# A change to a kernel

A Trainium2 kernel in raw Bass. Each change is traced through the code before it is run; then its result is given, and at the end why.

## The inputs

From the reference program:

~~~python
kernel_name = 'mk_xattn_ffn_d1_seqx_r4_c7e211'
~~~

The reference program's inputs, by name, type and shape:

~~~text
x: float32 [4, 512, 1024]
ctx_4096: float32 [4, 64, 1024]
L0_xattn_Wq: float32 [1536, 1024]
L0_xattn_Wk: float32 [384, 1024]
L0_xattn_Wv: float32 [384, 1024]
L0_xattn_Wo: float32 [1024, 1536]
L0_ffn_w_gate: float32 [2752, 1024]
L0_ffn_w_up: float32 [2752, 1024]
L0_ffn_w_down: float32 [1024, 2752]
~~~

## The kernel

This version passes the check below. Parts that the changes do not touch are left out, as marked.

~~~python
from contextlib import ExitStack
import concourse.bass as bass
from concourse import mybir
ALU = mybir.AluOpType
ACT = mybir.ActivationFunctionType
F32 = mybir.dt.float32
F16 = mybir.dt.float16
BF16 = mybir.dt.bfloat16
AX = mybir.AxisListType
P = 128
B = 4
T = 512
C = 64
S = T + C
D = 1024
KD = D // P
HD = 96
KV = 4
G = 4
H = KV * G
TT = T // P
ST = TT + 1
QC = 3
EPS = 1e-5
W_UP = 2.0 ** 6
O_UP = 2.0 ** 4
SCALE = float(HD) ** -0.5
NG = 3
NS = 4
EV = 16
I = 2752
# ... lines 32 to 35 left out
IC = -(-I // P)
I_LAST = I - (IC - 1) * P
QMAX = 127.0
S_MIN = 1e-8
MAGIC = 1.5 * 2.0 ** 23
TILES = B * TT
UNIT_STEPS = list(range(GU)) + [GU + 1, GU + 3]
NUNIT = GU + DN
def unit_shape(n):
# ... lines 45 to 58 stand in the diff
    return [("WO", kv, t, h) for t in range(TT) for h in range(2)]
# ... lines 60 to 81 stand in the diff
STAGE = stage_plan()
NW = len(STAGE)
def attention_phase(nc, x, ctxT, wqT, wkT, wvT, woT, w_gu, w_dn, x2, inv_d, gu_q, dn_q, s_d):
    uses = bank_plan()
    at = {u: i for i, u in enumerate(uses)}
    NU = len(uses)
    with ExitStack() as ctx:
        def sb(name, shape, dt):
            return ctx.enter_context(nc.sbuf_tensor(name, shape, dt))
# ... lines 91 to 94 left out
        ident = sb("ident", [P, P], F32)
        minus_half = sb("minus_half", [P, TT], F32)
        ident_b = sb("ident_b", [P, P], BF16)
        x_acc = sb("x_acc", [P, TT, D], F32)
        xc = sb("xc", [P, 2, D], F32)
        stats = sb("stats", [P, TT, 2, 6], F32)
        mean_var = sb("mean_var", [P, TT, 2], F32)
        var_eps = sb("var_eps", [P, TT], F32)
        rstd = sb("rstd", [P, TT], F32)
        xnT_hi = sb("xnT_hi", [P, KD, S], F16)
# ... lines 105 to 114 stand in the diff
        wv_lo = sb("wv_lo", [P, 3072], F16)
        q_hi = sb("q_hi", [P, 2, G, T], F16)
        q_lo = sb("q_lo", [P, 2, G, T], F16)
        k_hi = sb("k_hi", [P, KV, S], F16)
        k_lo = sb("k_lo", [P, KV, S], F16)
        v_sb = sb("v_sb", [P, ST, KV, HD + 1], F32)
        p_sb = sb("p_sb", [P, 2, ST, T], F32)
# ... lines 122 to 128 stand in the diff
        w_int = sb("w_int", [P, I], BF16)
        w_t = sb("w_t", [P, IC * P], BF16)
        w_amax = sb("w_amax", [P, 1], F32)
        w_inv = sb("w_inv", [P, 1], F32)
        s_now = sb("s_now", [P, NUNIT], F32)
        mx_parts = sb("mx_parts", [P, TT, G, 2], F32)
        mx = sb("mx", [P, TT, G], F32)
        m_row = sb("m_row", [P, T], F16)
        ps_g = [psum(f"ps_g{i}", [P, 512], F32) for i in range(NG)]
        ps_s = [psum(f"ps_s{i}", [P, 512], F32) for i in range(NS)]
        ps_o = psum("ps_o", [P, 512], F32)
        consts = sem("consts")
        dconsts = sem("dconsts")
        x_in = [sem(f"x_in{i}") for i in range(2)]
        acc_in = sem("acc_in")
        ctx_in_s = sem("ctx_in_s")
        w_in_s = sem("w_in_s")
        w_up = sem("w_up")
        w_out = sem("w_out")
# ... lines 148 to 151 left out
        ln_st = sem("ln_st")
        ln_pow = sem("ln_pow")
        ln_y = sem("ln_y")
        g_done = sem("g_done")
        s_done = sem("s_done")
        p_done = sem("p_done")
        pv_done = sem("pv_done")
        raw_done = sem("raw_done")
        ev_hi = sem("ev_hi")
        ev_lo = sem("ev_lo")
        ctx_hi = sem("ctx_hi")
        ctx_lo = sem("ctx_lo")
        v_done = sem("v_done")
        sum_in = sem("sum_in")
        inv_done = sem("inv_done")
        inv_out = sem("inv_out")
        inv_in = sem("inv_in")
        o_mul = sem("o_mul")
        o_hi_s = sem("o_hi_s")
        o_lo_s = sem("o_lo_s")
        mx_red = sem("mx_red")
        mx_done = sem("mx_done")
        m_neg = sem("m_neg")
# ... lines 175 to 177 left out
        reader = {"T": ev_lo, "K": ev_lo, "Q": ev_lo, "V": v_done, "M": mx_red, "MT": m_neg, "W": w_copied,
                  "WO": acc_done}
        split_kinds = ("T", "K", "Q")
        def kind_uses(kind):
            same = split_kinds if kind in split_kinds else (kind,)
            return [u for u in uses if u[0] in same]
        place = {u: kind_uses(u[0]).index(u) for u in uses}
# ... lines 185 to 196 stand in the diff
                sp.wait_ge(w_out, b * NW + (NW0 + n))
                if STAGE[n][0] == "w":
                    u = STAGE[n][1]
                    rows, cols = unit_shape(u)
                    src = (w_gu[bass.ds(b * (2 * QI) + u * P, rows), :] if u < GU
                           else w_dn[bass.ds(b * (DN * P) + (u - GU) * P, P), :])
                    sp.dma_start(w_in[0:rows, 0:cols], src).then_inc(w_in_s, EV)
                else:
                    kind, k = STAGE[n]
                    sp.dma_start(w_in[:], (wqT if kind == "q" else woT)[k]).then_inc(w_in_s, EV)
            def store_tile(b, u):
                blocks = -(-unit_shape(u)[1] // P)
                last = ("W", u, unit_banks(u) - 1)
# ... lines 210 to 257 stand in the diff
                    if ("MT", j // G + 1) in extra_uses(j):
                        place_maxima(b, j // G + 1)
                sp.dma_start(s_d[bass.ds(b, 1)].rearrange("o p n -> (o p) n"), s_now[:]).then_inc(s_stored, EV)
                for t in range(TT):
                    sp.wait_ge(acc_done, b * NACC + (place[("WO", KV - 1, t, 1)] + 2))
                    sp.dma_start(x2[bass.ds(b * T + t * P, P), :], x_acc[:, t, :]).then_inc(out_s, EV)
# ... lines 264 to 269 stand in the diff
            nc.gpsimd.memset(ident[:], 1.0).then_inc(consts, 1)
            pool.wait_ge(consts, 2)
            nc.gpsimd.affine_select(out=ident[:], in_=ident[:], pattern=[[-1, P]], compare_op=ALU.is_equal,
# ... lines 273 to 308 stand in the diff
                ws = [slice(c * KV * HD + k * HD, c * KV * HD + (k + 1) * HD) for c in range(KD)]
                three(o, [(wk_hi[:, w], wk_lo[:, w], xnT_hi[:, c, s], xnT_lo[:, c, s])
                          for c, w in enumerate(ws)]).then_inc(g_done, 1)
            def v_proj(b, s):
                rows = P if s < TT else C
                o = claim(b, ("V", s))[0:rows, 0:KV * HD]
                t = slice(s * P, s * P + rows)
                ws = [slice(c * KV * HD, (c + 1) * KV * HD) for c in range(KD)]
# ... lines 317 to 332 stand in the diff
                                          start=True, stop=True)
                else:
                    for i in range(TT):
                        mm = nc.tensor.matmul(o[:, i * C:(i + 1) * C], q_hi[0:HD, kv % 2, g, i * P:(i + 1) * P],
                                              k_hi[0:HD, kv, T:S], start=True, stop=True)
                mm.then_inc(g_done, 1)
            def max_rows(b, kv):
                o = claim(b, ("MT", kv))
                pe.wait_ge(mx_done, b * KV + (kv + 1))
# ... lines 342 to 370 stand in the diff
                if g == 0:
                    pe.wait_ge(w_out, b * NW + (NW0 + 1 + STAGE.index(("w", u))))
                for c in range(8 * g, min(8 * g + 8, -(-cols // P))):
                    w = min(P, cols - c * P)
                    at_c = (c - 8 * g) * P
                    mm = nc.tensor.transpose(o[0:w, at_c:at_c + rows], w_int[0:rows, c * P:c * P + w],
                                             ident_b[0:rows, 0:rows])
                mm.then_inc(g_done, 1)
            def out_proj(b, kv, t, h):
                if t == 0 and h == 0:
                    pe.wait_ge(o_lo_s, b * H + (kv + 1) * G)
                    pe.wait_ge(w_out, b * NW + (NW0 + 1 + STAGE.index(("o", kv))))
# ... lines 383 to 416 stand in the diff
        q_pieces = {q: [(q, slice(0, HD), slice(0, HD)), (G - 1, slice(HD, P), slice(32 * q, 32 * q + 32))]
                    for q in range(QC)}
        def head_rows(t_sb, kv, g):
            return t_sb[0:HD, kv % 2, g, :] if g < QC else t_sb[HD:P, kv % 2, :, :]
        def tmp_rows(g):
            return o_tmp[0:HD, 0, :] if g < QC else o_tmp[HD:P, :, :]
        @block.scalar
        def _(act):
            DOWN = 1.0 / W_UP
            def w_split(hi, b, n):
                act.wait_ge(w_in_s, b * (NW * EV) + n * EV)
                nc.scalar.activation(hi, w_in[:], ACT.Copy, scale=W_UP).then_inc(w_up, 1)
            def query_hi(b, kv, q):
# ... lines 430 to 447 stand in the diff
                w = w_in[0:rows, 0:cols]
                nc.scalar.activation(w, w, ACT.Copy, bias=MAGIC, scale=w_inv[0:rows, :]).then_inc(w_up, 1)
            def weights_out(b, u, g):
                rows, cols = unit_shape(u)
                filled(act, b, ("W", u, g))
                if g == 0:
# ... lines 454 to 460 stand in the diff
                if full < blocks:
# ... lines 462 to 470 stand in the diff
                    nc.scalar.activation(p_sb[0:rows, j % 2, t, :], ps_s[i % NS][0:rows, :], ACT.Exp,
# ... lines 472 to 534 stand in the diff
            def w_split(hi, lo, b, n):
# ... lines 536 to 546 stand in the diff
                dve.nop(nofuse=True)
# ... lines 548 to 576 stand in the diff
                    nc.vector.tensor_reduce(mx[:], mx_parts[:], AX.X, ALU.max).then_inc(mx_done, 1)
            def invert(b, j):
                dve.wait_ge(sum_in, b * (H * EV) + (j + 1) * EV)
                nc.vector.reciprocal(inv_col[:], sum_col[:]).then_inc(inv_done, 1)
# ... lines 581 to 591 stand in the diff
                s = s_now[0:rows, u:u + 1]
                first = b * (3 * NUNIT) + 3 * u
                dve.wait_ge(w_in_s, b * (NW * EV) + (NW0 + 1 + STAGE.index(("w", u))) * EV)
                nc.vector.tensor_reduce(w_amax[0:rows, :], w_in[0:rows, 0:cols], AX.X, ALU.max,
                                        apply_absolute_value=True).then_inc(w_small, 1)
                dve.wait_ge(w_small, first + 1)
                if u == 0:
                    dve.wait_ge(s_stored, b * EV + EV)
                nc.vector.tensor_scalar(s, w_amax[0:rows, :], 1.0 / QMAX, S_MIN, ALU.mult, ALU.max).then_inc(w_small, 1)
                dve.wait_ge(w_small, first + 2)
                nc.vector.reciprocal(w_inv[0:rows, :], s).then_inc(w_small, 1)
            def round_off(b, u):
                rows, cols = unit_shape(u)
                dve.wait_ge(w_up, b * NW + (NW0 + 1 + STAGE.index(("w", u))))
                nc.vector.tensor_scalar(w_int[0:rows, 0:cols], w_in[0:rows, 0:cols], MAGIC, None,
                                        ALU.subtract).then_inc(w_out, 1)
            def out_lo(b, j):
                kv, g = j // G, j % G
# ... lines 610 to 678 stand in the diff
    NUSE = QU * B
    TAIL = QI - 512
    with ExitStack() as ctx:
        def sb(name, shape, dt):
            return ctx.enter_context(nc.sbuf_tensor(name, shape, dt))
# ... lines 684 to 688 left out
        ident = sb("ident_h", [P, P], BF16)
        minus_half = sb("minus_half2", [P, 1], F32)
# ... lines 691 to 706 left out
        var_eps = sb("var_eps2", [P, 1], F32)
        rstd = sb("rstd2", [P, 1], F32)
# ... lines 709 to 792 left out
            def power(t):
                pool.wait_ge(x_small, t * NX + 4)
                nc.gpsimd.tensor_tensor(rstd[:], var_eps[:], minus_half[:], ALU.pow).then_inc(x_pow, 1)
# ... lines 796 to 1047 left out
    rows = [[kv * G * HD + (c * HD + i if i < HD else 3 * HD + 32 * c + i - HD) for c in range(QC) for i in range(P)]
            for kv in range(KV)]
# ... lines 1050 to 1069 left out
~~~

## The check

Each version is built for the chip and then run in the instruction-level simulator with its race detector on. The run must end, and the outputs must be finite and agree with the reference within bounds. A version can fail by a data race, a semaphore race, a deadlock, NaN or inf, wrong values, a read of memory that it has not written, or a refusal by the build. The simulator fills memory that was never written with NaN and refuses most reads of bytes that still belong to an earlier tile.

## Change 1, to the kernel above

~~~diff
--- before.py
+++ after.py
@@ -45,14 +45,29 @@
     return (P if n < GU - 1 else GU_LAST, D) if n < GU else (P, I)
 def unit_banks(n):
     return -(-unit_shape(n)[1] // 1024)
+T_STEPS = (9, 10, 11, 12)
+Q0_STEP = 13
+STEPS = H + 3
+PRO = [("T", t, h) for t in range(TT) for h in range(2)] + [("Q", 0, c) for c in range(QC)]
+NPRO = len(PRO)
+def opening():
+    kv_uses = [("K", k, h) for k in range(KV) for h in range(2)] + [("V", s) for s in range(ST)]
+    maxima = [("M", 0, g, t) for g in range(G) for t in range(ST)]
+    uses = kv_uses[:2]
+    for i, u in enumerate(kv_uses[2:]):
+        uses += [u] + maxima[3 * i:3 * i + 3]
+        if u == ("V", 2):
+            uses.append(("MT", 0))
+    return uses
+def max_uses(j):
+    kv, g = j // G, j % G
+    if g in (1, 2) and kv + 1 < KV:
+        return [("M", kv + 1, 2 * (g - 1) + i, t) for i in range(2) for t in range(ST)]
+    return []
 def bank_plan():
-    uses = [("T", t, h) for t in range(TT) for h in range(2)]
-    uses += [("K", k, h) for k in range(KV) for h in range(2)]
-    uses += [("V", s) for s in range(ST)]
-    uses += [("Q", 0, c) for c in range(QC)]
-    uses += [("M", 0, g, t) for g in range(G) for t in range(ST)] + [("MT", 0)]
-    for j in range(H + 2):
-        uses += extra_uses(j)
+    uses = opening()
+    for j in range(STEPS):
+        uses += max_uses(j) + extra_uses(j)
     uses += wo_uses(KV - 1)
     return uses
 def wo_uses(kv):
@@ -60,22 +75,24 @@
 def extra_uses(j):
     kv, g = j // G, j % G
     uses = [("W", n, i) for n, at_step in enumerate(UNIT_STEPS) if at_step == j - 1 for i in range(unit_banks(n))]
-    if kv >= KV:
-        return uses
     if g == 0 and kv + 1 < KV:
         uses += [("Q", kv + 1, c) for c in range(QC)]
-    if g in (1, 2) and kv + 1 < KV:
-        uses += [("M", kv + 1, 2 * (g - 1) + i, t) for i in range(2) for t in range(ST)]
-        if g == 2:
-            uses.append(("MT", kv + 1))
-    if g == 2 and kv >= 1:
+    if g == 3 and kv in (1, 2):
         uses += wo_uses(kv - 1)
+    if j in (H, H + 1):
+        uses += wo_uses(KV - 2)[(j - H) * TT:(j - H + 1) * TT]
+    if j in T_STEPS:
+        uses += [("T", T_STEPS.index(j), h) for h in range(2)]
+    if j == Q0_STEP:
+        uses += [("Q", 0, c) for c in range(QC)]
+    if g == 2 and kv + 1 < KV:
+        uses.append(("MT", kv + 1))
     return uses
-SPLITS = [("q", 1, -1), ("q", 2, 1), ("o", 0, 3), ("q", 3, 5), ("o", 1, 7), ("q", 0, 9), ("o", 2, 11), ("o", 3, 15)]
-NW0 = 3
+SPLITS = [("q", 2, 2), ("o", 0, 3), ("q", 3, 6), ("o", 1, 7), ("q", 0, 10), ("o", 2, 11), ("q", 1, 14), ("o", 3, 15)]
+NW0 = 4
 def stage_plan():
     plan = []
-    for j in range(-1, H):
+    for j in range(H):
         plan += [s[:2] for s in SPLITS if s[2] == j]
         plan += [("w", n) for n, at_step in enumerate(UNIT_STEPS) if at_step == j]
     return plan
@@ -105,10 +122,10 @@
         xnT_lo = sb("xnT_lo", [P, KD, S], F16)
         ctx_in = sb("ctx_in", [P, KD, C], F32)
         w_in = sb("w_in", [P, 3072], F32)
-        wq_hi = sb("wq_hi", [P, 2, 3072], F16)
-        wq_lo = sb("wq_lo", [P, 2, 3072], F16)
-        wo_hi = sb("wo_hi", [P, 3072], F16)
-        wo_lo = sb("wo_lo", [P, 3072], F16)
+        wq_hi = sb("wq_hi", [P, 3072], F16)
+        wq_lo = sb("wq_lo", [P, 3072], F16)
+        wo_hi = sb("wo_hi", [P, 2, 3072], F16)
+        wo_lo = sb("wo_lo", [P, 2, 3072], F16)
         wk_hi = sb("wk_hi", [P, 3072], F16)
         wk_lo = sb("wk_lo", [P, 3072], F16)
         wv_hi = sb("wv_hi", [P, 3072], F16)
@@ -122,7 +139,7 @@
         o_hi = sb("o_hi", [P, 2, QC, T], F16)
         o_lo = sb("o_lo", [P, 2, QC, T], F16)
         o_tmp = sb("o_tmp", [P, QC, T], F32)
-        o_raw = sb("o_raw", [P, T], F32)
+        o_raw = sb("o_raw", [P, 2, T], F32)
         sum_col = sb("sum_col", [P, TT], F32)
         inv_col = sb("inv_col", [P, TT], F32)
         inv_sum = sb("inv_sum", [P, T], F32)
@@ -185,12 +202,16 @@
         count = {kind: len(kind_uses(kind)) for kind in reader}
         NEV, NACC, NM = count["T"], count["WO"], count["M"]
         block = ctx.enter_context(nc.Block())
-        def bank(u):
-            return ps_g[at[u] % NG]
+        def bank(b, u):
+            return ps_g[(PRO.index(u) if b is None else at[u]) % NG]
         def filled(eng, b, u):
-            eng.wait_ge(g_done, b * NU + (at[u] + 2))
+            eng.wait_ge(g_done, PRO.index(u) + 1 if b is None else b * NU + (NPRO + at[u] + 1))
+        def split_no(b, u):
+            return PRO.index(u) + 1 if b is None else b * NEV + (NPRO + place[u] + 1)
+        def tile_no(b, t):
+            return t if b is None else b * TT + (TT + t)
         def split_to(kind, k):
-            return (wq_hi[:, k % 2, :], wq_lo[:, k % 2, :]) if kind == "q" else (wo_hi[:], wo_lo[:])
+            return (wq_hi[:], wq_lo[:]) if kind == "q" else (wo_hi[:, k % 2, :], wo_lo[:, k % 2, :])
         @block.sync
         def _(sp):
             def load_stage(b, n):
@@ -210,48 +231,61 @@
                 sp.wait_ge(w_copied, b * count["W"] + (place[last] + 1))
                 dst = gu_q[bass.ds(b * GU + u, 1)] if u < GU else dn_q[bass.ds(b * DN + (u - GU), 1)]
                 sp.dma_start(dst.rearrange("o p c -> (o p) c"), w_t[:, 0:blocks * P]).then_inc(w_stored, EV)
+            def load_tokens(b, t):
+                if t >= 2:
+                    filled(sp, b, ("T", t - 2, 1))
+                elif b is not None:
+                    sp.wait_ge(g_done, b * NU + NPRO)
+                row = t * P if b is None else ((b + 1) % B) * T + t * P
+                sp.dma_start(xc[:, t % 2, :], x[bass.ds(row, P), :]).then_inc(x_in[t % 2], EV)
             def place_maxima(b, kv):
                 sp.wait_ge(m_neg, b * KV + (kv + 1))
                 sp.dma_start(q_hi[HD:HD + 1, kv % 2, :, :], m_row[0:G, :]).then_inc(m_in, EV)
-            def invert_sums(b, j):
+            def sums_to_columns(b, j):
                 sp.wait_ge(raw_done, b * H + (j + 2))
-                sp.dma_start(sum_col[:], o_raw[HD:HD + 1, :]).then_inc(sum_in, EV)
+                sp.dma_start(sum_col[:], o_raw[HD:HD + 1, j % 2, :]).then_inc(sum_in, EV)
+            def inverses_to_all(b, j):
                 sp.wait_ge(inv_done, b * H + (j + 1))
                 sp.dma_start(inv_d[j], inv_col[:]).then_inc(inv_out, EV)
                 sp.wait_ge(inv_out, b * (H * EV) + (j + 1) * EV)
-                sp.wait_ge(o_mul, b * H + (j + 1))
+                sp.wait_ge(o_mul, b * H + (j + 2))
                 sp.dma_start(inv_sum[0:HD, :], inv_d[j].rearrange("p i -> (p i)").partition_broadcast(HD)).then_inc(
                     inv_in, EV)
             sp.sem_inc(out_s, EV)
             sp.sem_inc(w_stored, EV)
             sp.sem_inc(s_stored, EV)
-            for n, w in enumerate((wkT, wvT, wqT[0])):
-                if n:
-                    sp.wait_ge(w_out, n)
+            load_tokens(None, 0)
+            load_tokens(None, 1)
+            sp.dma_start(w_in[:], wqT[0]).then_inc(w_in_s, EV)
+            sp.dma_start(ctx_in[:], ctxT[0]).then_inc(ctx_in_s, EV)
+            load_tokens(None, 2)
+            load_tokens(None, 3)
+            for n, w in enumerate((wkT, wvT, wqT[1])):
+                sp.wait_ge(w_out, n + 1)
                 sp.dma_start(w_in[:], w).then_inc(w_in_s, EV)
             with sp.Fori(0, B) as b:
-                for t in range(TT):
-                    if t < 2:
-                        sp.wait_ge(g_done, b * NU + 1)
-                    else:
-                        filled(sp, b, ("T", t - 2, 1))
-                    sp.dma_start(xc[:, t % 2, :], x[bass.ds(b * T + t * P, P), :]).then_inc(x_in[t % 2], EV)
-                    if t == 1:
-                        sp.wait_ge(ctx_lo, b + 1)
-                        sp.dma_start(ctx_in[:], ctxT[bass.ds(b, 1)].rearrange("o p k c -> (o p) k c")).then_inc(
-                            ctx_in_s, EV)
-                load_stage(b, 0)
+                place_maxima(b, 0)
                 sp.wait_ge(out_s, b * (EV * TT) + EV)
                 sp.dma_start(x_acc[:], x[bass.ds(b * T, T), :].rearrange("(t p) d -> p t d", p=P)).then_inc(
                     acc_in, EV)
-                place_maxima(b, 0)
-                staged = 1
-                for j in range(H + 1):
+                staged = 0
+                for j in range(STEPS - 1):
+                    if j >= 2:
+                        inverses_to_all(b, j - 2)
                     for _ in [s for s in SPLITS if s[2] == j] + [u for u in UNIT_STEPS if u == j]:
                         load_stage(b, staged)
                         staged += 1
-                    if j:
-                        invert_sums(b, j - 1)
+                    if j == T_STEPS[0] - 2:
+                        load_tokens(b, 0)
+                        load_tokens(b, 1)
+                        sp.wait_ge(ctx_lo, b + 1)
+                        sp.dma_start(ctx_in[:], ctxT[bass.ds((b + 1) % B, 1)].rearrange("o p k c -> (o p) k c")).then_inc(
+                            ctx_in_s, EV)
+                    for t in (2, 3):
+                        if j == T_STEPS[t - 2] + 1:
+                            load_tokens(b, t)
+                    if 1 <= j <= H:
+                        sums_to_columns(b, j - 1)
                     for u, at_step in enumerate(UNIT_STEPS):
                         if at_step == j - 1:
                             store_tile(b, u)
@@ -264,6 +298,9 @@
             sp.wait_ge(s_stored, EV * B + EV)
             sp.wait_ge(w_stored, EV * NUNIT * B + EV)
             sp.wait_ge(out_s, EV * TT * B + EV)
+            for i in range(2):
+                sp.wait_ge(x_in[i], EV * (TT // 2) * (B + 1))
+            sp.wait_ge(ctx_in_s, EV * (B + 1))
         @block.gpsimd
         def _(pool):
             nc.gpsimd.memset(minus_half[:], -0.5).then_inc(consts, 1)
@@ -273,36 +310,42 @@
                                     fill=0.0, base=0, channel_multiplier=1).then_inc(consts, 1)
             pool.wait_ge(consts, 3)
             nc.gpsimd.tensor_copy(ident_b[:], ident[:]).then_inc(consts, 1)
+            def power(b, t):
+                pool.wait_ge(ln_st, tile_no(b, t) * 4 + 4)
+                nc.gpsimd.tensor_tensor(rstd[:, t:t + 1], var_eps[:, t:t + 1], minus_half[:, t:t + 1],
+                                        ALU.pow).then_inc(ln_pow, 1)
+            for t in range(TT):
+                power(None, t)
             with pool.Fori(0, B) as b:
                 for t in range(TT):
-                    pool.wait_ge(ln_st, b * (4 * TT) + (4 * t + 4))
-                    nc.gpsimd.tensor_tensor(rstd[:, t:t + 1], var_eps[:, t:t + 1], minus_half[:, t:t + 1],
-                                            ALU.pow).then_inc(ln_pow, 1)
+                    power(b, t)
         @block.tensor
         def _(pe):
             def claim(b, u):
-                i = at[u] - NG
-                if i >= 0:
-                    v = uses[i]
-                    ahead = 1 if v[0] == "WO" else 0
-                    pe.wait_ge(reader[v[0]], b * count[v[0]] + (place[v] + 1 + ahead))
+                if b is None:
+                    if PRO.index(u) >= NG:
+                        pe.wait_ge(ev_lo, PRO.index(u) - NG + 1)
+                elif at[u] >= NG:
+                    v = uses[at[u] - NG]
+                    before = {"WO": 1, "T": NPRO, "K": NPRO, "Q": NPRO}.get(v[0], 0)
+                    pe.wait_ge(reader[v[0]], b * count[v[0]] + (place[v] + 1 + before))
                 else:
                     pe.wait_ge(acc_done, b * NACC + 1)
-                return bank(u)
+                return bank(b, u)
             def three(o, pairs):
                 for i, (l_hi, l_lo, r_hi, r_lo) in enumerate(pairs):
                     nc.tensor.matmul(o, l_hi, r_hi, start=(i == 0), stop=False)
                     nc.tensor.matmul(o, l_hi, r_lo, start=False, stop=False)
                     mm = nc.tensor.matmul(o, l_lo, r_hi, start=False, stop=(i == len(pairs) - 1))
                 return mm
-            def transposes(b, t):
-                pe.wait_ge(ln_y, b * TT + (t + 1))
-                for h in range(2):
-                    o = claim(b, ("T", t, h))
-                    for i in range(4):
-                        c = (4 * h + i) * P
-                        mm = nc.tensor.transpose(o[:, i * P:(i + 1) * P], xc[:, t % 2, c:c + P], ident[:])
-                    mm.then_inc(g_done, 1)
+            def transposes(b, t, h):
+                if h == 0:
+                    pe.wait_ge(ln_y, tile_no(b, t) + 1)
+                o = claim(b, ("T", t, h))
+                for i in range(4):
+                    c = (4 * h + i) * P
+                    mm = nc.tensor.transpose(o[:, i * P:(i + 1) * P], xc[:, t % 2, c:c + P], ident[:])
+                mm.then_inc(g_done, 1)
             def k_proj(b, k, h):
                 o = claim(b, ("K", k, h))[0:HD, 0:S // 2]
                 s = slice(h * (S // 2), (h + 1) * (S // 2))
@@ -317,16 +360,17 @@
                 three(o, [(xnT_hi[:, c, t], xnT_lo[:, c, t], wv_hi[:, w], wv_lo[:, w])
                           for c, w in enumerate(ws)]).then_inc(g_done, 1)
             def q_proj(b, kv, q):
-                if q == 0:
-                    n = NW0 + 1 + STAGE.index(("q", kv)) if kv else NW0
-                    pe.wait_ge(w_out, b * NW + n)
+                if b is None:
+                    pe.wait_ge(w_out, 1)
+                elif q == 0:
+                    pe.wait_ge(w_out, b * NW + (NW0 if kv == 1 else NW0 + 1 + STAGE.index(("q", kv))))
                 o = claim(b, ("Q", kv, q))
                 ws = [slice(c * QC * P + q * P, c * QC * P + (q + 1) * P) for c in range(KD)]
-                three(o[:], [(wq_hi[:, kv % 2, w], wq_lo[:, kv % 2, w], xnT_hi[:, c, 0:T], xnT_lo[:, c, 0:T])
+                three(o[:], [(wq_hi[:, w], wq_lo[:, w], xnT_hi[:, c, 0:T], xnT_lo[:, c, 0:T])
                              for c, w in enumerate(ws)]).then_inc(g_done, 1)
             def max_scores(b, kv, g, t):
                 if g == 0 and t == 0:
-                    pe.wait_ge(ev_lo, b * NEV + (place[("Q", kv, QC - 1)] + 1))
+                    pe.wait_ge(ev_lo, split_no(b, ("Q", kv, QC - 1) if kv else ("K", 0, 1)))
                 o = claim(b, ("M", kv, g, t))
                 if t < TT:
                     mm = nc.tensor.matmul(o[:], q_hi[0:HD, kv % 2, g, t * P:(t + 1) * P], k_hi[0:HD, kv, 0:T],
@@ -342,29 +386,29 @@
                 for t in range(TT):
                     mm = nc.tensor.transpose(o[0:G, t * P:(t + 1) * P], mx[:, t, :], ident[:])
                 mm.then_inc(g_done, 1)
-            def scores(b, j):
+            def score_tile(b, j, t):
                 kv, g = j // G, j % G
-                if g == 0:
+                if g == 0 and t == 0:
                     pe.wait_ge(m_in, b * (EV * KV) + (kv + 1) * EV)
-                for t in range(ST):
-                    i = j * ST + t
-                    rows = P if t < TT else C
-                    pe.wait_ge(p_done, b * (H * ST) + (i + 1))
-                    o = ps_s[i % NS][0:rows, :]
-                    ks = slice(t * P, t * P + rows)
-                    nc.tensor.matmul(o, k_hi[0:HD + 1, kv, ks], q_hi[0:HD + 1, kv % 2, g, :], start=True, stop=False)
-                    nc.tensor.matmul(o, k_hi[0:HD, kv, ks], q_lo[0:HD, kv % 2, g, :], start=False, stop=False)
-                    nc.tensor.matmul(o, k_lo[0:HD, kv, ks], q_hi[0:HD, kv % 2, g, :], start=False,
-                                     stop=True).then_inc(s_done, 1)
-            def p_times_v(b, j):
+                i = j * ST + t
+                rows = P if t < TT else C
+                pe.wait_ge(p_done, b * (H * ST) + (i + 1))
+                o = ps_s[i % NS][0:rows, :]
+                ks = slice(t * P, t * P + rows)
+                nc.tensor.matmul(o, k_hi[0:HD + 1, kv, ks], q_hi[0:HD + 1, kv % 2, g, :], start=True, stop=False)
+                nc.tensor.matmul(o, k_hi[0:HD, kv, ks], q_lo[0:HD, kv % 2, g, :], start=False, stop=False)
+                nc.tensor.matmul(o, k_lo[0:HD, kv, ks], q_hi[0:HD, kv % 2, g, :], start=False,
+                                 stop=True).then_inc(s_done, 1)
+            def pv_tile(b, j, t):
                 kv = j // G
-                pe.wait_ge(raw_done, b * H + (j + 1))
-                for t in range(ST):
-                    rows = P if t < TT else C
-                    pe.wait_ge(p_done, b * (H * ST) + (NS + j * ST + t + 1))
-                    mm = nc.tensor.matmul(ps_o[0:HD + 1, :], v_sb[0:rows, t, kv, :], p_sb[0:rows, j % 2, t, :],
-                                          start=(t == 0), stop=(t == ST - 1))
-                mm.then_inc(pv_done, 1)
+                rows = P if t < TT else C
+                if t == 0:
+                    pe.wait_ge(raw_done, b * H + (j + 1))
+                pe.wait_ge(p_done, b * (H * ST) + (NS + j * ST + t + 1))
+                mm = nc.tensor.matmul(ps_o[0:HD + 1, :], v_sb[0:rows, t, kv, :], p_sb[0:rows, j % 2, t, :],
+                                      start=(t == 0), stop=(t == ST - 1))
+                if t == ST - 1:
+                    mm.then_inc(pv_done, 1)
             def weight_transposes(b, u, g):
                 rows, cols = unit_shape(u)
                 o = claim(b, ("W", u, g)).bitcast(BF16)
@@ -383,34 +427,35 @@
                 o = claim(b, ("WO", kv, t, h))
                 ts = slice(t * P, (t + 1) * P)
                 ws = [slice(c * D + h * 512, c * D + h * 512 + 512) for c in range(QC)]
-                three(o[:], [(o_hi[:, kv % 2, c, ts], o_lo[:, kv % 2, c, ts], wo_hi[:, w], wo_lo[:, w])
+                three(o[:], [(o_hi[:, kv % 2, c, ts], o_lo[:, kv % 2, c, ts], wo_hi[:, kv % 2, w], wo_lo[:, kv % 2, w])
                              for c, w in enumerate(ws)]).then_inc(g_done, 1)
-            step = {"Q": q_proj, "M": max_scores, "MT": max_rows, "WO": out_proj, "W": weight_transposes}
-            pe.sem_inc(g_done, 1)
+            step = {"T": transposes, "K": k_proj, "V": v_proj, "Q": q_proj, "M": max_scores, "MT": max_rows, "WO": out_proj, "W": weight_transposes}
             pe.sem_inc(pv_done, 2)
             pe.wait_ge(consts, 4)
             pe.wait_ge(dconsts, 2)
+            for u in PRO:
+                if u == ("Q", 0, 0):
+                    pe.wait_ge(ev_lo, 2 * TT)
+                step[u[0]](None, *u[1:])
+            pe.wait_ge(ev_lo, NPRO)
+            pe.wait_ge(w_out, NW0 - 1)
             with pe.Fori(0, B) as b:
-                for t in range(TT):
-                    transposes(b, t)
-                pe.wait_ge(ev_lo, b * NEV + 2 * TT)
-                pe.wait_ge(ctx_lo, b + 2)
-                pe.wait_ge(w_out, b * NW + NW0)
-                for k in range(KV):
-                    for h in range(2):
-                        k_proj(b, k, h)
-                for s in range(ST):
-                    v_proj(b, s)
-                for u in uses:
-                    if u[:2] in (("Q", 0), ("M", 0), ("MT", 0)):
-                        step[u[0]](b, *u[1:])
+                pe.wait_ge(ev_lo, b * NEV + NPRO)
+                pe.wait_ge(ctx_lo, b + 1)
+                for u in opening():
+                    step[u[0]](b, *u[1:])
                 pe.wait_ge(v_done, b * ST + ST)
-                for j in range(H + 2):
-                    if j < H:
-                        scores(b, j)
-                    if 1 <= j <= H:
-                        p_times_v(b, j - 1)
+                for j in range(STEPS):
+                    tiles = [(score_tile, j, t) for t in range(ST)] if j < H else []
+                    tiles += [(pv_tile, j - 1, t) for t in range(ST)] if 1 <= j <= H else []
+                    maxima = max_uses(j)
+                    for i, (tile, head, t) in enumerate(tiles):
+                        tile(b, head, t)
+                        for u in maxima[i:i + 1]:
+                            max_scores(b, *u[1:])
                     for u in extra_uses(j):
+                        if u == ("Q", 0, 0):
+                            pe.wait_ge(ev_lo, split_no(b, ("T", TT - 1, 1)))
                         step[u[0]](b, *u[1:])
                 for u in wo_uses(KV - 1):
                     out_proj(b, *u[1:])
@@ -430,18 +475,18 @@
                 u = ("Q", kv, q)
                 filled(act, b, u)
                 for head, rows, dst in q_pieces[q]:
-                    ins = nc.scalar.activation(q_hi[dst, kv % 2, head, :], bank(u)[rows, :], ACT.Copy, scale=DOWN)
+                    ins = nc.scalar.activation(q_hi[dst, kv % 2, head, :], bank(b, u)[rows, :], ACT.Copy, scale=DOWN)
                 ins.then_inc(ev_hi, 1)
             def neg_max(b, kv):
                 u = ("MT", kv)
                 filled(act, b, u)
                 if kv:
                     act.wait_ge(m_in, b * (EV * KV) + kv * EV)
-                nc.scalar.activation(m_row[0:G, :], bank(u)[0:G, :], ACT.Copy, scale=-1.0).then_inc(m_neg, 1)
+                nc.scalar.activation(m_row[0:G, :], bank(b, u)[0:G, :], ACT.Copy, scale=-1.0).then_inc(m_neg, 1)
             def copy_raw(b, j):
                 act.wait_ge(pv_done, b * H + (j + 3))
                 act.wait_ge(o_mul, b * H + (j + 1))
-                nc.scalar.activation(o_raw[0:HD + 1, :], ps_o[0:HD + 1, :], ACT.Copy).then_inc(raw_done, 1)
+                nc.scalar.activation(o_raw[0:HD + 1, j % 2, :], ps_o[0:HD + 1, :], ACT.Copy).then_inc(raw_done, 1)
             def lift(b, u):
                 rows, cols = unit_shape(u)
                 act.wait_ge(w_small, b * (3 * NUNIT) + 3 * (u + 1))
@@ -454,7 +499,7 @@
                     act.wait_ge(w_stored, b * (NUNIT * EV) + (u + 1) * EV)
                 blocks = min(8, -(-cols // P) - 8 * g)
                 full = min(8, cols // P - 8 * g)
-                o = bank(("W", u, g)).bitcast(BF16)
+                o = bank(b, ("W", u, g)).bitcast(BF16)
                 dst = w_t[:, 8 * g * P:(8 * g + full) * P].rearrange("p (m r) -> p m r", m=full)
                 src = o[:, 0:full * P].rearrange("p (m r) -> p m r", m=full)
                 ins = nc.scalar.activation(dst[:, :, 0:rows], src[:, :, 0:rows], ACT.Copy)
@@ -462,9 +507,10 @@
                     ins = nc.scalar.activation(w_t[0:I_LAST, (IC - 1) * P:IC * P], o[0:I_LAST, full * P:blocks * P],
                                                ACT.Copy)
                 ins.then_inc(w_copied, 1)
-            def exps(b, j):
-                act.wait_ge(pv_done, b * H + (j + 1))
-                for t in range(ST):
+            def exps(b, j, some):
+                if 0 in some:
+                    act.wait_ge(pv_done, b * H + (j + 1))
+                for t in some:
                     rows = P if t < TT else C
                     i = j * ST + t
                     act.wait_ge(s_done, b * (H * ST) + (i + 1))
@@ -472,63 +518,68 @@
                                          scale=SCALE).then_inc(p_done, 1)
             def out_hi(b, j):
                 kv, g = j // G, j % G
-                act.wait_ge(o_mul, b * H + (j + 2))
+                act.wait_ge(o_mul, b * H + (j + 3))
                 if g == 0 and kv >= 2:
                     filled(act, b, ("WO", kv - 2, TT - 1, 1))
                 nc.scalar.activation(head_rows(o_hi, kv, g), tmp_rows(g), ACT.Copy, scale=O_UP).then_inc(o_hi_s, 1)
             act.wait_ge(dconsts, 4)
             act.sem_inc(p_done, NS)
             act.sem_inc(raw_done, 1)
-            w_split(wk_hi[:], 0, 1)
-            w_split(wv_hi[:], 0, 2)
-            w_split(wq_hi[:, 0, :], 0, 3)
+            def tokens_hi(b, t, h):
+                u = ("T", t, h)
+                filled(act, b, u)
+                nc.scalar.activation(xnT_hi[:, 4 * h:4 * h + 4, t * P:(t + 1) * P],
+                                     bank(b, u).rearrange("p (k n) -> p k n", k=4), ACT.Copy).then_inc(ev_hi, 1)
+            def context_hi(n):
+                act.wait_ge(ctx_in_s, n * EV)
+                nc.scalar.activation(xnT_hi[:, :, T:S], ctx_in[:], ACT.Copy).then_inc(ctx_hi, 1)
+            def keys_hi(b, k, h):
+                u = ("K", k, h)
+                filled(act, b, u)
+                nc.scalar.activation(k_hi[0:HD, k, h * (S // 2):(h + 1) * (S // 2)],
+                                     bank(b, u)[0:HD, 0:S // 2], ACT.Copy, scale=DOWN).then_inc(ev_hi, 1)
+            def values(b, s):
+                rows = P if s < TT else C
+                u = ("V", s)
+                filled(act, b, u)
+                nc.scalar.activation(v_sb[0:rows, s, :, 0:HD],
+                                     bank(b, u)[0:rows, 0:KV * HD].rearrange("p (k d) -> p k d", k=KV),
+                                     ACT.Copy, scale=DOWN).then_inc(v_done, 1)
+            step = {"T": tokens_hi, "K": keys_hi, "V": values, "Q": query_hi, "MT": neg_max, "W": weights_out}
+            w_split(wq_hi[:], 0, 1)
+            for u in PRO[:2 * TT]:
+                step[u[0]](None, *u[1:])
+            context_hi(1)
+            w_split(wk_hi[:], 0, 2)
+            for u in PRO[2 * TT:]:
+                step[u[0]](None, *u[1:])
+            w_split(wv_hi[:], 0, 3)
+            w_split(wq_hi[:], 0, 4)
             with act.Fori(0, B) as b:
-                for t in range(TT):
-                    for h in range(2):
-                        u = ("T", t, h)
-                        filled(act, b, u)
-                        nc.scalar.activation(xnT_hi[:, 4 * h:4 * h + 4, t * P:(t + 1) * P],
-                                             bank(u).rearrange("p (k n) -> p k n", k=4), ACT.Copy).then_inc(ev_hi, 1)
-                act.wait_ge(ctx_in_s, b * EV + EV)
-                nc.scalar.activation(xnT_hi[:, :, T:S], ctx_in[:], ACT.Copy).then_inc(ctx_hi, 1)
-                for k in range(KV):
-                    for h in range(2):
-                        u = ("K", k, h)
-                        filled(act, b, u)
-                        nc.scalar.activation(k_hi[0:HD, k, h * (S // 2):(h + 1) * (S // 2)],
-                                             bank(u)[0:HD, 0:S // 2], ACT.Copy, scale=DOWN).then_inc(ev_hi, 1)
-                w_split(split_to("q", 1)[0], b, NW0 + 1)
-                for s in range(ST):
-                    rows = P if s < TT else C
-                    u = ("V", s)
-                    filled(act, b, u)
-                    nc.scalar.activation(v_sb[0:rows, s, :, 0:HD],
-                                         bank(u)[0:rows, 0:KV * HD].rearrange("p (k d) -> p k d", k=KV),
-                                         ACT.Copy, scale=DOWN).then_inc(v_done, 1)
-                for q in range(QC):
-                    query_hi(b, 0, q)
-                neg_max(b, 0)
-                for j in range(H + 2):
+                for u in opening():
+                    if u[0] in step:
+                        step[u[0]](b, *u[1:])
+                for j in range(STEPS):
                     if j < H:
-                        exps(b, j)
-                    if j >= 2:
-                        out_hi(b, j - 2)
+                        exps(b, j, (0, 1))
+                    if j >= 3:
+                        out_hi(b, j - 3)
+                    if j < H:
+                        exps(b, j, (2, 3, 4))
                     if 1 <= j <= H:
                         copy_raw(b, j - 1)
-                    for n, (kind, k, at_step) in enumerate(SPLITS):
+                    for kind, k, at_step in SPLITS:
                         if at_step == j:
-                            if kind == "o" and k:
-                                filled(act, b, ("WO", k - 1, TT - 1, 1))
+                            if kind == "o" and k >= 2:
+                                filled(act, b, ("WO", k - 2, TT - 1, 1))
                             w_split(split_to(kind, k)[0], b, NW0 + 1 + STAGE.index((kind, k)))
                     for u in extra_uses(j):
-                        if u[0] == "Q":
-                            query_hi(b, *u[1:])
-                        elif u[0] == "MT":
-                            neg_max(b, u[1])
-                        elif u[0] == "W":
-                            weights_out(b, *u[1:])
+                        if u[0] in step:
+                            step[u[0]](b, *u[1:])
                     if j in UNIT_STEPS:
                         lift(b, UNIT_STEPS.index(j))
+                    if j == T_STEPS[-1]:
+                        context_hi(b + 2)
         @block.vector
         def _(dve):
             DOWN = 1.0 / W_UP
@@ -536,11 +587,12 @@
                 dve.wait_ge(w_up, b * NW + n)
                 nc.vector.scalar_tensor_tensor(lo, w_in[:], W_UP, hi, ALU.mult, ALU.subtract).then_inc(w_out, 1)
             def low_part(b, u, lo, src, scale, hi):
-                dve.wait_ge(ev_hi, b * NEV + (place[u] + 1))
+                dve.wait_ge(ev_hi, split_no(b, u))
                 nc.vector.scalar_tensor_tensor(lo, src, scale, hi, ALU.mult, ALU.subtract).then_inc(ev_lo, 1)
             def layernorm(b, t):
-                first = b * (4 * TT) + 4 * t
-                dve.wait_ge(x_in[t % 2], b * (EV * TT // 2) + (t // 2 + 1) * EV)
+                first = tile_no(b, t) * 4
+                dve.wait_ge(x_in[t % 2], (t // 2 + 1) * EV if b is None else b * (EV * TT // 2) + (
+                    TT // 2 + t // 2 + 1) * EV)
                 for h in range(2):
                     nc.vector.bn_stats(stats[:, t, h, :], xc[:, t % 2, h * 512:(h + 1) * 512]).then_inc(ln_st, 1)
                 dve.wait_ge(ln_st, first + 2)
@@ -548,29 +600,36 @@
                 nc.vector.bn_aggr(mean_var[:, t, :], stats[:, t, :, :]).then_inc(ln_st, 1)
                 dve.wait_ge(ln_st, first + 3)
                 nc.vector.tensor_scalar(var_eps[:, t:t + 1], mean_var[:, t, 1:2], EPS, None, ALU.add).then_inc(ln_st, 1)
-                dve.wait_ge(ln_pow, b * TT + (t + 1))
+                dve.wait_ge(ln_pow, tile_no(b, t) + 1)
                 nc.vector.tensor_scalar(xc[:, t % 2, :], xc[:, t % 2, :], mean_var[:, t, 0:1], rstd[:, t:t + 1],
                                         ALU.subtract, ALU.mult).then_inc(ln_y, 1)
-            def tokens_lo(b, t):
-                for h in range(2):
-                    u = ("T", t, h)
-                    low_part(b, u, xnT_lo[:, 4 * h:4 * h + 4, t * P:(t + 1) * P],
-                             bank(u).rearrange("p (k n) -> p k n", k=4), 1.0,
-                             xnT_hi[:, 4 * h:4 * h + 4, t * P:(t + 1) * P])
+            def tokens_lo(b, t, h):
+                u = ("T", t, h)
+                low_part(b, u, xnT_lo[:, 4 * h:4 * h + 4, t * P:(t + 1) * P],
+                         bank(b, u).rearrange("p (k n) -> p k n", k=4), 1.0,
+                         xnT_hi[:, 4 * h:4 * h + 4, t * P:(t + 1) * P])
+            def context_lo(n):
+                dve.wait_ge(ctx_hi, n)
+                nc.vector.tensor_tensor(xnT_lo[:, :, T:S], ctx_in[:], xnT_hi[:, :, T:S], ALU.subtract).then_inc(
+                    ctx_lo, 1)
+            def keys_lo(b, k, h):
+                s = slice(h * (S // 2), (h + 1) * (S // 2))
+                u = ("K", k, h)
+                low_part(b, u, k_lo[0:HD, k, s], bank(b, u)[0:HD, 0:S // 2], DOWN, k_hi[0:HD, k, s])
             def query_lo(b, kv, q):
                 u = ("Q", kv, q)
-                dve.wait_ge(ev_hi, b * NEV + (place[u] + 1))
+                dve.wait_ge(ev_hi, split_no(b, u))
                 for head, rows, dst in q_pieces[q]:
-                    ins = nc.vector.scalar_tensor_tensor(q_lo[dst, kv % 2, head, :], bank(u)[rows, :], DOWN,
+                    ins = nc.vector.scalar_tensor_tensor(q_lo[dst, kv % 2, head, :], bank(b, u)[rows, :], DOWN,
                                                          q_hi[dst, kv % 2, head, :], ALU.mult, ALU.subtract)
                 ins.then_inc(ev_lo, 1)
-            def max_part(b, u):
-                _, kv, g, t = u
+            def max_part(b, kv, g, t):
+                u = ("M", kv, g, t)
                 filled(dve, b, u)
                 if t < TT:
-                    nc.vector.tensor_reduce(mx_parts[:, t, g, 0:1], bank(u)[:], AX.X, ALU.max).then_inc(mx_red, 1)
+                    nc.vector.tensor_reduce(mx_parts[:, t, g, 0:1], bank(b, u)[:], AX.X, ALU.max).then_inc(mx_red, 1)
                 else:
-                    nc.vector.tensor_reduce(mx_parts[:, :, g, 1], bank(u)[:, 0:TT * C].rearrange(
+                    nc.vector.tensor_reduce(mx_parts[:, :, g, 1], bank(b, u)[:, 0:TT * C].rearrange(
                         "p (t c) -> p t c", t=TT), AX.X, ALU.max).then_inc(mx_red, 1)
                 if t == TT and g == G - 1:
                     dve.wait_ge(mx_red, b * NM + (place[u] + 1))
@@ -581,11 +640,11 @@
             def normalise(b, j):
                 dve.wait_ge(inv_in, b * (H * EV) + (j + 1) * EV)
                 if j % G < QC:
-                    ins = nc.vector.tensor_tensor(tmp_rows(j % G), o_raw[0:HD, :], inv_sum[0:HD, :], ALU.mult)
+                    ins = nc.vector.tensor_tensor(tmp_rows(j % G), o_raw[0:HD, j % 2, :], inv_sum[0:HD, :], ALU.mult)
                 else:
                     for c in range(QC):
                         r = slice(32 * c, 32 * c + 32)
-                        ins = nc.vector.tensor_tensor(o_tmp[HD:P, c, :], o_raw[r, :], inv_sum[r, :], ALU.mult)
+                        ins = nc.vector.tensor_tensor(o_tmp[HD:P, c, :], o_raw[r, j % 2, :], inv_sum[r, :], ALU.mult)
                 ins.then_inc(o_mul, 1)
             def tile_scale(b, u):
                 rows, cols = unit_shape(u)
@@ -610,69 +669,70 @@
                 dve.wait_ge(o_hi_s, b * H + (j + 1))
                 nc.vector.scalar_tensor_tensor(head_rows(o_lo, kv, g), tmp_rows(g), O_UP, head_rows(o_hi, kv, g),
                                                ALU.mult, ALU.subtract).then_inc(o_lo_s, 1)
-            def add_out(b, u):
-                _, kv, t, h = u
+            def add_out(b, kv, t, h):
+                u = ("WO", kv, t, h)
                 filled(dve, b, u)
                 if kv == 0 and t == 0 and h == 0:
                     dve.wait_ge(acc_in, b * EV + EV)
                 if kv:
                     dve.wait_ge(acc_done, b * NACC + (place[("WO", kv - 1, t, h)] + 2))
                 xs = x_acc[:, t, h * 512:(h + 1) * 512]
-                nc.vector.scalar_tensor_tensor(xs, bank(u)[:], 1.0 / (W_UP * O_UP), xs, ALU.mult,
+                nc.vector.scalar_tensor_tensor(xs, bank(b, u)[:], 1.0 / (W_UP * O_UP), xs, ALU.mult,
                                                ALU.add).then_inc(acc_done, 1)
             nc.vector.memset(k_hi[HD:P, :, :], 1.0).then_inc(dconsts, 1)
             nc.vector.memset(v_sb[:, :, :, HD:HD + 1], 1.0).then_inc(dconsts, 1)
-            dve.sem_inc(ctx_lo, 1)
-            nc.vector.memset(w_t[:], 0.0).then_inc(dconsts, 1)
+            nc.vector.memset(w_t[:].bitcast(F32), 0.0).then_inc(dconsts, 1)
             nc.vector.memset(s_now[:], 1.0).then_inc(dconsts, 1)
-            dve.sem_inc(o_mul, 1)
+            dve.sem_inc(o_mul, 2)
             dve.sem_inc(acc_done, 1)
-            w_split(wk_hi[:], wk_lo[:], 0, 1)
-            w_split(wv_hi[:], wv_lo[:], 0, 2)
-            w_split(wq_hi[:, 0, :], wq_lo[:, 0, :], 0, 3)
+            step = {"T": tokens_lo, "K": keys_lo, "Q": query_lo, "M": max_part, "WO": add_out}
+            layernorm(None, 0)
+            layernorm(None, 1)
+            w_split(wq_hi[:], wq_lo[:], 0, 1)
+            for t in range(TT):
+                for h in range(2):
+                    tokens_lo(None, t, h)
+                if t + 2 < TT:
+                    layernorm(None, t + 2)
+            context_lo(1)
+            w_split(wk_hi[:], wk_lo[:], 0, 2)
+            for u in PRO[2 * TT:]:
+                step[u[0]](None, *u[1:])
+            w_split(wv_hi[:], wv_lo[:], 0, 3)
+            w_split(wq_hi[:], wq_lo[:], 0, 4)
             with dve.Fori(0, B) as b:
-                for t in range(TT + 1):
-                    if t < TT:
-                        layernorm(b, t)
-                    if t:
-                        tokens_lo(b, t - 1)
-                dve.wait_ge(ctx_hi, b + 1)
-                nc.vector.tensor_tensor(xnT_lo[:, :, T:S], ctx_in[:], xnT_hi[:, :, T:S], ALU.subtract).then_inc(
-                    ctx_lo, 1)
-                for k in range(KV):
-                    for h in range(2):
-                        u = ("K", k, h)
-                        s = slice(h * (S // 2), (h + 1) * (S // 2))
-                        low_part(b, u, k_lo[0:HD, k, s], bank(u)[0:HD, 0:S // 2], DOWN, k_hi[0:HD, k, s])
-                w_split(*split_to("q", 1), b, NW0 + 1)
-                for q in range(QC):
-                    query_lo(b, 0, q)
-                for g in range(G):
-                    for t in range(ST):
-                        max_part(b, ("M", 0, g, t))
-                for j in range(H + 2):
-                    if j >= 2:
-                        normalise(b, j - 2)
+                for u in opening():
+                    if u[0] in step:
+                        step[u[0]](b, *u[1:])
+                for j in range(STEPS):
+                    if j >= 3:
+                        normalise(b, j - 3)
+                    if 2 <= j <= H:
+                        invert(b, j - 2)
                     if j - 1 in UNIT_STEPS:
                         round_off(b, UNIT_STEPS.index(j - 1))
-                    if j >= 2:
-                        out_lo(b, j - 2)
+                    for u in max_uses(j)[:ST]:
+                        max_part(b, *u[1:])
+                    if j >= 3:
+                        out_lo(b, j - 3)
+                    for u in max_uses(j)[ST:]:
+                        max_part(b, *u[1:])
                     for kind, k, at_step in SPLITS:
                         if at_step == j:
                             w_split(*split_to(kind, k), b, NW0 + 1 + STAGE.index((kind, k)))
-                    if 1 <= j <= H:
-                        invert(b, j - 1)
+                    if j == H:
+                        invert(b, H - 1)
                     for u in extra_uses(j):
-                        if u[0] == "Q":
-                            query_lo(b, *u[1:])
-                        elif u[0] == "M":
-                            max_part(b, u)
-                        elif u[0] == "WO":
-                            add_out(b, u)
+                        if u[0] in step:
+                            step[u[0]](b, *u[1:])
                     if j in UNIT_STEPS:
                         tile_scale(b, UNIT_STEPS.index(j))
+                    if j + 1 in T_STEPS:
+                        layernorm(b, T_STEPS.index(j + 1))
+                    if j == T_STEPS[-1]:
+                        context_lo(b + 2)
                 for u in wo_uses(KV - 1):
-                    add_out(b, u)
+                    add_out(b, *u[1:])
 def ffn_phase(nc, x2, gu_q, dn_q, s_d, out):
     NR = 4
     QU = 3
~~~

### Trace

1. Hunks in order.
- Plan: `T_STEPS`, `Q0_STEP`, `STEPS` = 19, `PRO`, `opening`, `max_uses`; new `extra_uses`, `SPLITS`, `NW0` = 4, `range(H)`.
- Buffers: `wq_*` one slot, `wo_*` two, `o_raw` two.
- Helpers `bank`, `filled`, `split_no`, `tile_no` take `b is None`.
- SP: `load_tokens`; the inversion is cut into `sums_to_columns` and `inverses_to_all`; prologue loads; next-batch loads; tail waits.
- Pool: `power`. PE: new `claim`, tilewise scores and PV interleaved with maxima.
- ACT and DVE: prologue, `opening()`, normalisation three steps late, `o_mul` seeded with 2, `w_t` memset as F32.

2. Space, in bytes per partition.
- Constants, `x_acc`, `xc`, statistics: 784+16384+8192+256 = 25616.
- `xnT` 18432, `ctx_in` 2048, `w_in` 12288, `wq` 12288, `wo` 24576, `wk` and `wv` 24576: 119824.
- `q` 16384, `k` 9216, `v_sb` 7760, `p_sb` 20480, `o_hi/lo` 12288, `o_tmp` 6144, `o_raw` 4096: 196192.
- Sums 32, `inv_sum` 2048, `w_int` 5504, `w_t` (IC = 22) 5632, small items about 252, `m_row` 1024: about 210684.

The Trainium skill's SBUF page gives about 208 KiB usable, 212992. About 2300 remain, enough for padding of the small tensors; lines 91–94 are unseen.

3. Counts. `PRO` is 8 T plus 3 Q, so NPRO = 11. A batch holds K 8, Q 12, T 8, so NEV = 28. At the start of batch b, `ev_lo` must be 28b+11, and `pe.wait_ge(ev_lo, b * NEV + NPRO)` matches. `g_done` has lost its seed of 1, and `filled` now asks `NPRO + at[u] + 1`, which agrees. `x_in` asks 16 and 32 in the prologue, then 32b+48 and 32b+64. `ln_st` uses `tile_no*4`, and 4 prologue tiles precede batch 0. These agree.

4. Do order and `uses` agree? `opening()` gives two K, then 11 further uses with 3 maxima each; 20 maxima are used up at i = 6, V2 is i = 8, so MT(0) follows all maxima. PE steps j = 1, 2, 5, 6, 9, 10 have ten tiles and ten maxima, so none is dropped. `uses` puts `max_uses` before `extra_uses`, as PE does; ACT and DVE walk the same filtered order.

5. Is a `ps_g` bank taken early? Prologue index 3 waits `ev_lo` 1. In batch 0 the first three K follow `ev_lo` ≥ 11. In batch 1 they wait `acc_done >= NACC+1`, and the last uses are WO. A T, K or Q predecessor gets `before` = 11; `ev_lo` follows `ev_hi`, so both readers are done. PV and score groups stay open only in `ps_o` and `ps_s`, separate banks from the interleaved maxima.

6. Does next-batch T overwrite `xnT_hi` too soon? Q(3) reads it at j = 8; T(0) is at j = 9. The ACT write waits `filled` for T(0,0), later on the same PE than Q(3); matmuls complete in program order per the Trainium skill's TensorE page. The context columns are written at j = 12, after K and V of the opening. `ctx_in` reloads after `ctx_lo >= b+1`. Batch b+1 waits `ctx_lo >= b+2`, which `context_lo(b+2)` supplies.

7. Does Q0 at j = 13 hit live queries? Parity 0 was last read by scores 8 to 11; steps 12 to 15 read parity 1. `filled` for Q0 comes after those matmuls. `PE` first waits for T(3,1) through `split_no`.

8. Single `wq`: Q1 at j = 0, overwritten at 2; Q2 at 4, overwritten at 6; Q3 at 8, overwritten at 10; Q0 at 13, overwritten at 14. `query_hi` of the last chunk waits its `filled` before ACT reaches each split, and DVE waits `w_up`. Q1 of the next batch asks `w_out >= b*NW+4`, after every stage of the last batch. `wo` slot k%2: o2 at 11 waits WO(0) of step 7, o3 at 15 waits WO(1) of step 11.

9. Token slots: SP loads t = 0, 1 at j = 7 after `b*NU+NPRO`, past all earlier transposes. t = 2 at j = 10 waits T(0,1) from step 9; t = 3 at 11 waits T(1,1). `layernorm(2)` is at the end of DVE step 10, after SP's loads of that step. No circle.

10. Normalisation. `copy_raw(j)` needs `o_mul` b·16+j+1; with seed 2, normalise(j−2) is done, the previous holder of that `o_raw` slot. `inverses_to_all(j)` asks j+2, so normalise(j−1) has left `inv_sum`. `out_hi(j)` asks j+3, its own. `sum_col` is reloaded after `inv_done` of its predecessor.

At j = 16: DVE inverts 14, SP sends it and waits `inv_out`, then `sums_to_columns(15)`; DVE's `invert(15)` waits that `sum_in`, so `inv_col` is free. Normalise(15) falls on j = 18, inside STEPS.

11. Can the engines lock? At step 10, SP waits invert(8) on DVE, which needs sums from SP step 9. Loading q0 waits `round_off` of the unit before; loading the unit waits the split, which needs ACT after `copy_raw(9)`, which needs PV. PE's maxima need DVE's first five reads, which stand before `out_lo`; `out_lo` needs ACT's `out_hi`, behind only exps 0 and 1, whose score tiles lead the PE step. Score tile 4 needs exp 0. Every edge points back. Prologue: SP's wq load precedes its wait on T(0,1), so DVE's split after two layernorms is fed.

12. Output rows: WO(2) at 16 and 17 needs `o_lo_s` for head 11, made at step 14; WO(3) needs head 15, step 18. `out_hi(12)` at step 15 waits WO(1) before reusing parity 1.

13. Legality: `o_raw[r, j % 2, :]` and `inv_sum[r, :]` start in the same quadrant. `w_t` is 2816 bf16, so 1408 F32 words. `(b + 1) % B` on a loop value and `bitcast` of an access pattern rest on the builder, which the printed lines do not settle; nothing printed contradicts them.

14. Weighing: no fault was found. The riskiest new access is the next batch's T and Q0 writing `xnT` and `q_hi` inside the running batch, closed by `filled` together with PE order. Small build risk remains in step 13 and in the space margin. A pass is expected.

Verdict before the run: it passes the check (chance of passing: 87 in 100).

### Result

The version failed with a data race.

~~~text
RaceCondition: Single-core race (core 0)
WRITE(o_tmp) without proper synchronization with prior op READ(o_tmp) which is DVE instruction #309, but this WRITE is only synchronized with DVE instructions through #308.
Prior Instruction I-5225 : DVE TensorScalarPtr wait:S[o_hi_s]>=R[DVE_tmp_5222] out=[dt.float16@o_lo_set+1536:[[3072, 96], [1, 512]]] in=[dt.float32@o_tmp_set:[[1536, 96], [1, 512]], 16, dt.float16@o_hi_set+1536:[[3072, 96], [1, 512]]] op0=AluOpType.mult reverse0=False op1=AluOpType.subtract reverse1=False apply_transpose=False is_tensor_scalar_addr=False is_scalar_tensor_tensor=True is_tensor_tensor_scan=False negate_second_output=False  update:S[o_lo_s]++1
Current Instruction I-5231 : DVE TensorTensor wait:S[inv_in]>=R[DVE_tmp_5214] out=[dt.float32@o_tmp_set:[[1536, 96], [1, 512]]] in=[dt.float32@o_raw_set+512:[[1024, 96], [1, 512]], dt.float32@inv_sum_set:[[512, 96], [1, 512]]] op=AluOpType.mult  update:S[o_mul]++1
~~~

## Trying a fix

The write, `I-5231`, is `normalise` of head 5 (`o_raw_set+512`, odd slot); the read, `I-5225`, is `out_lo` of head 4 (`o_lo_set+1536`). Both touch `o_tmp[0:HD, 0, :]`. Before the change `invert(b, j - 1)` stood after `out_lo(b, j - 2)`, so the next `normalise`'s `inv_in` wait also proved that read finished. The change calls `invert(b, j - 2)` before `out_lo(b, j - 3)`: in DVE step 7 `invert` of head 5 precedes `out_lo` of head 4, hence #309 is not covered. Steps with `tile_scale` or `layernorm` wait on later DVE increments and hide the gap; step 7 has no `layernorm`, and whether it has a `tile_scale` rests on `GU`, which is left out. Step 10 of the trace missed this reader. A repair must make `normalise` wait for the previous head's `o_lo_s`, which serves every step and keeps the new order. Head 0 follows the opening's `mx_red` wait.

~~~diff
--- before.py
+++ after.py
@@ -639,4 +639,6 @@
                 nc.vector.reciprocal(inv_col[:], sum_col[:]).then_inc(inv_done, 1)
             def normalise(b, j):
+                if j:
+                    dve.wait_ge(o_lo_s, b * H + j)
                 dve.wait_ge(inv_in, b * (H * EV) + (j + 1) * EV)
                 if j % G < QC:
~~~

`o_lo_s` has no seed and rises once per head, so b * H + j means `out_lo` of head j - 1 has finished reading `o_tmp`. That instruction stands earlier on the same DVE, so the wait closes no circle, and no buffer grows. `o_raw`, `inv_sum`, `sum_col` and `inv_col` keep their guards. The remaining risk is another ordering that the old `invert` position supplied, or a later fault that this race hid. Chance of passing: 86 in 100.

The patched version passed the check.

The run confirms the wait; the patched version was not run on a chip. It cures the fault, with slightly more order than the bytes need: at g = 0 and g = 3 the preceding head uses other partitions.

"In DVE step 7" names the wrong pair, a guess resting on `GU`. That step's eight `add_out` calls give cover, since `claim` waits `acc_done`; likely it is heads 12 and 13, steps 15 and 16. That `GU` gives step 15 no `tile_scale`, which would supply cover, is taken as likely, since the line is left out. "A repair must" is too strong as well: calling `invert` after `out_lo` again would also restore the cover, but it would give up the new order.

## Why change 1 failed

The deciding rule comes from the message: order on the DVE queue alone does not count as synchronization. Until the change, a round trip through SP, begun after the read, protected `o_tmp`; no line named it.

Whether a chip is harmed is unclear: the Trainium skill's VectorE page measures same-engine read-after-write hazards, not this write-after-read.

The trace in hindsight. Step 10 followed `o_raw`, `inv_sum`, `sum_col` and the `o_mul` counts, but never asked who had last read `o_tmp` before `normalise` writes it. Step 14 then looked for the risk in `xnT` and `q_hi`.

The removed lines showed the loss: `invert` and `out_lo` changed places, and no line of `normalise` named `o_lo_s`.

If 15 is not in `UNIT_STEPS`, running DVE step 15 by hand would have left `w_split` for `("o", 3, 15)` as the only DVE work after `out_lo(12)` in that step. Its `w_up` wait reaches back through ACT to a load, and through that load's `w_out` wait to the stage before, whose DVE work precedes `out_lo(12)`; it does not reach that `out_lo`.

Step 11's "Every edge points back" concerns deadlock and says nothing about this order.

To carry over. When a software-pipelined loop moves an instruction whose semaphore round trip returns to the same engine, list the buffers that the trip used to protect and check that the next access to each is still ordered, directly or through a chain of waits, after the earlier accesses that it conflicts with, those of the same engine included.
